# A change to a kernel

A Trainium2 kernel in raw Bass. Each change is traced through the code before it is run; then its result is given, and at the end why.

## The inputs

From the reference program:

~~~python
kernel_name = 'mk_adaln_d1_jaxref_r8_3c0ce7'
~~~

The reference program's inputs, by name, type and shape:

~~~text
L0_attn_hidden_states: float32 [1, 2048, 256]
L0_attn_in_proj_w: float32 [1024, 256]
L0_attn_conv_w: float32 [512, 1, 4]
L0_attn_conv_b: float32 [512]
L0_attn_x_proj_w: float32 [160, 512]
L0_attn_dt_proj_w: float32 [512, 128]
L0_attn_dt_proj_b: float32 [512]
L0_attn_A_log: float32 [512, 16]
L0_attn_D: float32 [512]
L0_attn_out_proj_w: float32 [256, 512]
L0_ffn_gate_w: float32 [64, 256]
L0_ffn_gu_w: float32 [64, 128, 256]
L0_ffn_dp_w: float32 [64, 256, 64]
L0_ffn_sh_gate_w: float32 [64, 256]
L0_ffn_sh_up_w: float32 [64, 256]
L0_ffn_sh_down_w: float32 [256, 64]
L0_ffn_sh_gate1_w: float32 [1, 256]
L0_c: float32 [1, 256]
L0_wmod: float32 [256, 1536]
~~~

## The kernel

This version passes the check below. Parts that the changes do not touch are left out, as marked.

~~~python
from contextlib import ExitStack
import concourse.bass as bass
from concourse import mybir
P = 128
def adaln_mamba_moe(nc, x_in, in_proj, conv_w, conv_b, x_proj, dt_proj, dt_b, a_log, d_skip,
                    out_proj, router, pair_w, cond, wmod, out):
    fp32 = mybir.dt.float32
    bf16 = mybir.dt.bfloat16
    i32 = mybir.dt.int32
    ALU = mybir.AluOpType
    ACT = mybir.ActivationFunctionType
    AX = mybir.AxisListType
    L, H = x_in.shape
    KH = H // P
    DB = conv_b.shape[1]
    TAPS = conv_w.shape[2]
    N = a_log.shape[2]
    R = dt_proj.shape[0]
    E = router.shape[2] - 1
    PAIRS = pair_w.shape[0]
    T = 512
    CH = L // T
    TT = T // P
    EPS = 1e-5
    BODIES = 8
    SLOTS = 4
    HALVES = 2
# ... lines 28 to 37 left out
    ROUND = PIECES + DB
    FREE = 1
    ctx = ExitStack()
    with ctx:
        def sb(name, shape, dt=fp32):
            return ctx.enter_context(nc.sbuf_tensor(name, shape, dt))
        def sem(name):
            return ctx.enter_context(nc.semaphore(name))
# ... lines 46 to 48 left out
        w_xp = sb("w_xp", [P, DB, R + 2 * N])
        w_dt = sb("w_dt", [R, DB * P])
        b_dt = sb("b_dt", [P, DB])
        a_neg = sb("a_neg", [P, DB, N])
        d_sk = sb("d_sk", [P, DB])
        w_out = sb("w_out", [P, DB, H])
        w_rt = sb("w_rt", [P, KH, E + 1])
        ident = sb("ident", [P, P])
        zeros_bf = sb("zeros_bf", [P, T], bf16)
        c_col = sb("c_col", [P, KH])
        c_th = sb("c_th", [P, KH])
# ... lines 60 to 68 stand in the diff
        x_mid = [sb(f"x_mid{i}", [P, TT, H]) for i in range(2)]
        stats = sb("stats", [P, 2 * TT, 6])
        mean_var = sb("mean_var", [P, 2 * TT, 2])
# ... lines 72 to 78 left out
        z_gate = sb("z_gate", [P, DB, T])
        dt = [sb(f"dt{i}", [P, DB, T]) for i in range(2)]
        dtu = sb("dtu", [P, DB, T])
        y = sb("y", [P, DB, T])
        dt_low = sb("dt_low", [R, T])
# ... lines 84 to 90 stand in the diff
        states = sb("states", [P, HALVES, DB, T])
        prod = sb("prod", [P, 2, 2, T])
        carry = sb("carry", [P, DB, N])
        w_gu = sb("w_gu", [P, SLOTS, GU])
        w_down = sb("w_down", [P, SLOTS, H])
        w_rep = sb("w_rep", [P, SLOTS, T])
        d_diag = w_rep[:, :, 0:P]
# ... lines 98 to 102 left out
        o_fm = tmp_b[:, 0:KH, :]
# ... lines 104 to 112 left out
        bank = [ctx.enter_context(nc.psum_tensor(f"bank{i}", [P, T], fp32)) for i in range(8)]
        gate_ps, up_ps, out_ps = bank[0:2], bank[2], bank[4:6]
        b_ps = bank[3]
        b_ps_first = bank[5]
        def b_in_psum(p, i):
            return p == 0 or not (isinstance(i, int) and i == 0)
        def b_bank(p):
            return b_ps_first if p == 0 else b_ps
# ... lines 121 to 126 stand in the diff
            if in_seam(p, i, c, e):
                return bank[5] if p == 1 else bank[3]
            if p == 0:
                return bank[6 + e]
            return bank[1] if i == 0 and e == 0 else bank[6]
# ... lines 132 to 135 left out
        def piece_bank(index):
            if index < PIECES:
                b = (index - KH) % DB if index < KH + DB else index - KH - DB - 1
                return bank[(6, 7, 2, 3)[b]] if KH <= index < KH + DB or KH + DB < index < PIECES - 1 \
                    else bank[5 if index in (1, PIECES - 1) else 4]
            if index < ROUND + PIECES:
                return bank[4]
            return bank[4] if index % ROUND >= PIECES and index % 2 else bank[7]
# ... lines 144 to 148 left out
        logits_ps, w_ps = bank[3], bank[5]
        after_logits = logits_ps[:, 0:TT * (E + 1)].rearrange("p (t e) -> p t e", e=E + 1)
        e_val, sh_th = after_logits[:, :, 0:E], after_logits[:, :, E:E + 1]
# ... lines 152 to 157 stand in the diff
        dve_setup = sem("dve_setup")
        dve_setup_steps = sem("dve_setup_steps")
        silu_c_th = sem("silu_c_th")
        silu_c_rep = sem("silu_c_rep")
        mod_ready = sem("mod_ready")
        setup_done = sem("setup_done")
# ... lines 164 to 169 stand in the diff
        dve_post = sem("dve_post")
        xn_ready = sem("xn_ready")
        xn2_ready = sem("xn2_ready")
        xn2T_ready = sem("xn2T_ready")
        piece_ready = sem("piece_ready")
        piece_read = sem("piece_read")
# ... lines 176 to 182 left out
        u_th_ready = sem("u_th_ready")
        u_ready = sem("u_ready")
        y_started = sem("y_started")
        bc_written = sem("bc_written")
        dt_ready = sem("dt_ready")
        dtu_first = sem("dtu_first")
        dtu_ready = sem("dtu_ready")
        b_arrived = [sem(f"b_arrived{i}") for i in range(HALVES)]
        c_arrived = [sem(f"c_arrived{i}") for i in range(HALVES)]
        b_ps_ready = sem("b_ps_ready")
# ... lines 193 to 227 left out
            eng.wait_ge(signal, value)
            eng.sem_inc(waits_passed, 1)
        SA, CA, GA, SB, CB, GB = range(6)
# ... lines 231 to 238 stand in the diff
            return slice(0, SH) if is_shared(j) else slice(0, P)
        def at_quarters(eng, p, quarter, piece):
            for k in range(QUARTERS):
                quarter(k // SLOTS, k % SLOTS)
                piece(k)
        @block.sync
# ... lines 245 to 264 stand in the diff
                    .then_inc(x_arrived, 16)
            def write_bc(c):
                sp.wait_ge(piece_read, KH + 2 if c == 0 else reads(c * ROUND + PIECES))
                sp.dma_start(bc_dram[c % 2], bc_low[:]).then_inc(bc_written, 16)
            def load_b(p, i, hf):
                before, body = (p - 1, BODIES - 1) if isinstance(i, int) and i == 0 else (p, i - 1)
                if before > 0 and b_in_psum(before, body):
                    wait_alone(sp, b_ps_ready, b_copies(before, body, hf))
                else:
                    wait_alone(sp, dbu_done[hf], (i + p * BODIES) * 2 + FREE)
                sp.dma_start(b_rep[:, hf, :], bc_dram[p % 2][bass.ds(i * HALVES + hf, 1), :].to_broadcast([P, T])) \
                    .then_inc(b_arrived[hf], 16)
            def load_c(p, i, hf):
                wait_alone(sp, prod_done[hf], (i + p * BODIES) * SLOTS + FREE)
                sp.dma_start(c_repl[:, hf, :],
                             bc_dram[p % 2][bass.ds(i * HALVES + hf + N, 1), :].to_broadcast([P, T])) \
                    .then_inc(c_arrived[hf], 16)
            def load_gate_up(m, j, s):
                if not isinstance(j, int) or j >= SLOTS:
                    sp.wait_ge(up_ready, j - SLOTS + m * PAIRS + 1)
                elif m > 0:
                    sp.wait_ge(up_ready, m * PAIRS - (SLOTS - j) % SLOTS)
                else:
                    sp.wait_ge(conv_ready, 2 * DB)
                sp.dma_start(w_gu[:, s, :], pair_w[bass.ds(j, 1), :, 0:GU].rearrange("a p n -> (a p) n")) \
                    .then_inc(gu_arrived[s], 16)
            def load_down(m, j, s, before):
                wait_alone(sp, pair_done[s], m * LOADS[s] + before + FREE)
                sp.dma_start(w_down[:, s, :], pair_w[bass.ds(j, 1), :, GU:].rearrange("a p n -> (a p) n")) \
                    .then_inc(down_arrived[s], 16)
            def load_routing(m, j, s):
                for e in range(2):
                    sp.dma_start(w_rep[64 * e:64 * e + 64, s, :],
                                 w_dram[m % 2][bass.ds(j * 2 + e, 1), :].to_broadcast([64, T])) \
                        .then_inc(wrep_arrived[s], 16)
            def store(m):
                sp.wait_ge(out_ready, (m + 1) * (TT // 2))
# ... lines 302 to 314 stand in the diff
                    loaded = p > 0 and i == 0
                    if scan and c == 0 and not loaded:
                        load_b(p, i, 1)
                    elif scan and c == 2 and not (isinstance(i, int) and i == BODIES - 1):
                        load_b(p, i + 1, 0)
                    if moe and isinstance(i, int) and i == 1 and c == 0:
                        sp.wait_ge(w_written, 16 * (m + 1))
                        for j in range(SLOTS):
                            load_routing(m, j, j)
                    if scan and c % 2 == 0 and not loaded:
                        load_c(p, i, c // 2)
                    if moe and not (isinstance(i, int) and i <= 1):
# ... lines 327 to 348 left out
                if p + 1 < CH:
                    sp.wait_ge(bc_written, 16 * (p + 2))
# ... lines 351 to 360 left out
            sp.wait_ge(stored, 16 * CH + FREE)
            sp.wait_ge(w_written, 16 * CH)
            sp.wait_ge(bc_written, 16 * CH)
        @block.gpsimd
        def _(pool):
            for signal in prod_done + carry_saved:
                pool.sem_inc(signal, FREE)
            nc.gpsimd.memset(ident[:], 0.0).then_inc(ident_ready, 1)
            pool.wait_ge(ident_ready, 1)
            nc.gpsimd.affine_select(out=ident[:], in_=ident[:], compare_op=ALU.not_equal, fill=1.0, base=0,
                                    pattern=[[-1, P]], channel_multiplier=1).then_inc(ident_ready, 1)
            def make_dtu(p):
# ... lines 373 to 375 left out
                for half in range(1 if p == 0 else 0, 2):
                    blocks = slice(2 * half, 2 * half + 2)
                    pool.wait_ge(dt_ready, p * DB + 2 * half + 2)
                    nc.gpsimd.tensor_tensor(dtu[:, blocks, :], dt[p % 2][:, blocks, :], u[:, blocks, :],
                                            ALU.mult).then_inc(dtu_ready, 1)
            def quarter(p, i, c):
# ... lines 382 to 386 left out
                for e in range(2):
                    d = 2 * r + e
                    pool.wait_ge(scan_done, g * 2 * SLOTS + 2 * c + e + 1 + 2 * FREE)
                    nc.gpsimd.tensor_tensor(prod[:, r, e, :], states[:, hf, d, :], c_repl[:, hf, :],
                                            ALU.mult).then_inc(prod_done[hf], 1)
# ... lines 392 to 394 left out
                    if p > 0:
                        pool.wait_ge(y_started, p)
                        pool.wait_ge(prod_done[hf], g * SLOTS + d + 1 + FREE)
                        nc.gpsimd.tensor_tensor(y[:, d, :], y[:, d, :], prod[:, r, e, :],
                                                ALU.add).then_inc(acc_done, 1)
            def shared_inputs(i):
                pool.wait_ge(b_arrived[1], (i + 1) * 16)
                pool.wait_ge(scan_done, i * 2 * SLOTS + 2 * FREE)
                nc.gpsimd.tensor_tensor(d_bu_shared[:], dtu[:, 2:4, :],
                                        b_rep[:, 1:2, :].to_broadcast([P, 2, T]), ALU.mult) \
# ... lines 405 to 418 stand in the diff
                for c in range(SLOTS):
# ... lines 420 to 425 stand in the diff
                    for c in range(SLOTS):
# ... lines 427 to 434 stand in the diff
                    .then_inc(done, 1)
            def gate_piece(p, k):
                if 1 <= k < 1 + DB:
                    b = k - 1
                    index = p * ROUND + PIECES + b
                    if b == 0:
                        if p > 0:
                            sca.wait_ge(attn_ready, p * (TT // 2))
                    sca.wait_ge(piece_ready, index + 1)
                    nc.scalar.activation(tmp_c[:, b, :], piece_bank(index)[:], ACT.Tanh, scale=0.5) \
                        .then_inc(z_ready, 1)
            def pre_piece(c, k):
                first = c * ROUND
# ... lines 448 to 451 left out
                for b in range(DB):
                    _, tap_slot, _, tanh_slot, _ = conv_slots(c, b)
                    ps = piece_bank(first + KH + b)
                    if k == tanh_slot:
                        sca.wait_ge(conv_ready, c * DB + b + 1)
                        nc.scalar.activation(tmp_b[:, b, :], ps[:], ACT.Tanh).then_inc(u_th_ready, 1)
                for b in range(DB):
                    _, tap_slot, _, tanh_slot, _ = conv_slots(c, b)
                    ps = piece_bank(first + KH + b)
                    if k == tap_slot:
                        sca.wait_ge(piece_ready, first + KH + b + 1)
# ... lines 463 to 465 left out
                        nc.scalar.activation(ps[:], ps[:], ACT.Identity, bias=b_conv[:, b:b + 1],
                                             scale=w_conv[:, b, TAPS - 1:TAPS]).then_inc(tap_ready, 1)
                if 6 <= k < 6 + KH:
                    index = first + k - 6
                    sca.wait_ge(piece_ready, index + 1)
                    modulate(h_attn, piece_bank(index), CA, SA, k - 6, piece_read)
                elif k == 18:
                    index = first + KH + DB
                    sca.wait_ge(piece_ready, index + 1)
                    nc.scalar.activation(dt_low[:], piece_bank(index)[:], ACT.Copy).then_inc(piece_read, 1)
                elif 20 <= k < 20 + DB:
                    b = k - 20
                    index = first + KH + DB + 1 + b
                    sca.wait_ge(piece_ready, index + 1)
                    nc.scalar.activation(dt[c % 2][:, b, :], piece_bank(index)[:], ACT.Identity,
                                         bias=b_dt[:, b:b + 1]).then_inc(piece_read, 1)
                elif k == 25:
# ... lines 483 to 485 left out
                    sca.wait_ge(piece_ready, index + 1)
                    nc.scalar.activation(bc_low[:], piece_bank(index)[0:2 * N, :], ACT.Copy) \
                        .then_inc(piece_read, 1)
            def softplus(c):
                sca.wait_ge(piece_read, reads(c * ROUND + PIECES))
# ... lines 491 to 494 left out
            def start_y(p):
                sca.wait_ge(gated, p * DB)
                sca.wait_ge(u_ready, (p + 1) * DB)
                for b in range(DB):
                    last = nc.scalar.activation(y[:, b, :], u[:, b, :], ACT.Copy, scale=d_sk[:, b:b + 1])
                last.then_inc(y_started, 1)
            def decay(p, i, c, e):
                unit = (i + p * BODIES) * 2 * SLOTS + 2 * c + e
                d = 2 * (c % 2) + e
                sca.wait_ge(scan_done, unit - da_banks(p, i, c, e) + 1 + 2 * FREE)
                nc.scalar.activation(da_bank(p, i, c, e)[:], dt[p % 2][:, d, :], ACT.Exp,
# ... lines 506 to 512 stand in the diff
                nc.scalar.activation(b_bank(p)[:], b_rep[:, hf, :], ACT.Copy).then_inc(b_ps_ready, 1)
            def pair_tanh(m, j, q):
# ... lines 515 to 517 left out
                nc.scalar.activation(act[rows, q, :], gate_ps[q][rows, :], ACT.Tanh, scale=0.5).then_inc(th_ready, 1)
            def outputs(m):
                for k in range(KH):
                    sca.wait_ge(o_ready, m * KH + k + 1)
                    nc.scalar.activation(o_fm[:, k, :], out_ps[k][:], ACT.Copy,
                                         scale=gb_col[:, k:k + 1]).then_inc(ofm_ready, 1)
            def router(p, k):
# ... lines 525 to 531 left out
                elif k == 2:
# ... lines 533 to 538 left out
            def first_chunk():
                def take_conv(b):
                    ps = piece_bank(KH + b)
                    sca.wait_ge(piece_ready, KH + b + 1)
                    if b == 0:
                        sca.wait_ge(hist_saved, 1)
                    nc.scalar.activation(u_raw[:, b, TAPS - 1:], ps[:], ACT.Copy).then_inc(u_raw_ready, 1)
# ... lines 546 to 566 stand in the diff
                sca.wait_ge(piece_ready, KH + DB + 2)
                nc.scalar.activation(bc_low[:], piece_bank(PIECES - 1)[0:2 * N, :], ACT.Copy).then_inc(piece_read, 1)
                for b in range(DB):
                    sca.wait_ge(piece_ready, KH + DB + 2 + b + 1)
                    nc.scalar.activation(dt[0][:, b, :], piece_bank(KH + DB + 1 + b)[:], ACT.Softplus,
                                         bias=b_dt[:, b:b + 1]).then_inc(dt_ready, 1)
# ... lines 573 to 584 stand in the diff
                    return p + 1 < CH and k in (AHEAD if moe else AHEAD_FIRST)
                def quarter(i, c):
                    if scan and moe and i == 0:
                        if c == 0:
                            decay(p, 0, 2, 1)
                        elif c == 1:
                            decay(p, 0, 3, 0)
                            decay(p, 0, 3, 1)
                        elif c == 3:
                            first_decay(1, 0)
                        return
                    if scan and not (runs_ahead(i * SLOTS + c - 1) or moe and i == 1 and c == 0):
                        first_decay(i, c)
                    if moe and i > 0:
                        pair_tanh(m, (i - 1) * SLOTS + c, c % 2)
                    if scan:
                        decay(p, i, c, 1)
# ... lines 602 to 611 stand in the diff
                    sca.wait_ge(dt_ready, DB)
                at_quarters(sca, p, quarter, piece)
                late = list(range(PAIRS - LATE, PAIRS)) if moe else []
                for j in late[:1]:
                    pair_tanh(m, j, j % 2)
                if p + 1 < CH:
                    softplus(p + 1)
                    nc.scalar.activation(c_th[:], c_th[:], ACT.Exp)
                for j in late[1:3]:
                    pair_tanh(m, j, j % 2)
                if p + 1 < CH:
# ... lines 623 to 625 left out
                    start_y(p + 1)
                    decay(p + 1, 0, 0, 1)
# ... lines 628 to 633 stand in the diff
                        modulate(h_moe, bank[6 + k], CB, SB, k, moe_ready)
                if p + 1 < CH:
                    sca.wait_ge(moe_ready, p * KH + 1)
                    decay(p + 1, 0, 1, 1)
                    if moe:
                        sca.wait_ge(inter_ready, p * PAIRS + 1)
                    decay(p + 1, 0, 2, 0)
                if moe:
                    outputs(m)
        @block.vector
        def _(dve):
            v = nc.vector
            def steps(counted, base):
                count = [base]
                def step(ins):
                    ins.then_inc(counted, 1)
                    count[0] += 1
                def sync():
                    dve.wait_ge(counted, count[0])
                return step, sync
            step, sync = steps(dve_setup_steps, 0)
# ... lines 655 to 663 left out
            def norm_root(step, sync, first, end):
                cols = slice(first, end)
# ... lines 666 to 682 left out
            def norm_apply(dst, src, first, ready):
                for t in range(TT):
                    last = v.tensor_scalar(dst[:, t, :], src[:, t, :], mean_var[:, first + t, 0:1],
                                           rstd[:, first + t:first + t + 1], ALU.subtract, ALU.mult)
                last.then_inc(ready, 1)
            def setup():
# ... lines 689 to 693 left out
                step(v.memset(carry[:], 0.0))
                step(v.memset(u_raw[:, :, T:T + TAPS - 1], 0.0))
                step(v.memset(w_tok[:], 0.0))
                step(v.memset(ones[:], 1.0))
                dve.wait_ge(silu_c_th, 1)
                step(v.scalar_tensor_tensor(c_col[:], c_th[:], 1.0, c_col[:], ALU.add, ALU.mult))
                sync()
                step(v.tensor_scalar(c_col[:], c_col[:], 0.5, None, ALU.mult))
                sync()
                for k in range(KH):
                    last = v.tensor_scalar(c_rep[:, k, :], ones[:], c_col[:, k:k + 1], None, ALU.mult)
                last.then_inc(silu_c_rep, 1)
            def setup_attention():
                dve.wait_ge(mod_ready, 1)
                v.tensor_copy(mod_col[:, SA * KH:SA * KH + KH], gate_ps[0][:, SA * KH:SA * KH + KH])
# ... lines 709 to 740 stand in the diff
                if 1 <= k < 1 + DB:
                    b = k - 1
                    dve.wait_ge(z_ready, p * DB + b + 1)
                    v.scalar_tensor_tensor(z_gate[:, b, :], tmp_c[:, b, :], 1.0,
                                           piece_bank(p * ROUND + PIECES + b)[:], ALU.add, ALU.mult) \
                        .then_inc(z_read, 1)
            def pre_piece(c, k):
                for b in range(DB):
# ... lines 749 to 755 stand in the diff
                    _, _, conv_slot, _, u_slot = conv_slots(c, b)
                    ps = piece_bank(c * ROUND + KH + b)
                    if k == conv_slot and c != 1:
                        dve.wait_ge(tap_ready, c * DB + b + 1)
                        for tap in range(TAPS - 1):
                            ins = v.scalar_tensor_tensor(ps[:], u_raw[:, b, tap:tap + T], w_conv[:, b, tap:tap + 1],
                                                         ps[:], ALU.mult, ALU.add)
# ... lines 763 to 767 left out
            def inputs(p, i, c):
# ... lines 769 to 776 left out
                    return
                in_psum = b_in_psum(p, i)
# ... lines 779 to 785 stand in the diff
                v.tensor_tensor(d_bu[:, r], dtu[:, 2 * r:2 * r + 2, :],
                                b_row.to_broadcast([P, 2, T]), ALU.mult) \
                    .then_inc(dbu_done[hf], 1)
            def unit(p, i, c, e):
# ... lines 790 to 798 left out
                v.tensor_tensor_scan(states[:, hf, d, :], da_bank(p, i, c, e)[:], d_input[:, e, :],
                                     carry[:, d, bass.ds(i * HALVES + hf, 1)], ALU.mult, ALU.add) \
# ... lines 801 to 806 left out
            def pair_up(m, j, q):
# ... lines 808 to 811 left out
                v.tensor_tensor(gate_ps[q][rows, :], act[rows, q, :], up, ALU.mult).then_inc(product_ready, 1)
            def pair_weigh(m, j, s, arrivals):
# ... lines 814 to 819 left out
                v.tensor_tensor(inter[rows, q, :], gate_ps[q][rows, :], w_rep[rows, s, :], ALU.mult).then_inc(inter_ready, 1)
# ... lines 821 to 827 left out
            def gating(p):
# ... lines 829 to 833 left out
                for b in range(DB):
                    v.scalar_tensor_tensor(tmp_c[:, b, :], bank[b][:] if p == 0 else y[:, b, :], 0.5,
                                           z_gate[:, b, :], ALU.mult, ALU.mult).then_inc(gated, 1)
            def next_stats(c):
                dve.wait_ge(xn_ready, c)
                dve.wait_ge(x_arrived, (c + 1) * 16)
                norm_stats(post_step, post_sync, x_tok[c % 3], TT)
            def residual(p):
# ... lines 842 to 844 left out
                for k in range(TT // 2):
                    tiles = slice(2 * k, 2 * k + 2)
                    dve.wait_ge(attn_ready, p * (TT // 2) + k + 1)
                    v.tensor_tensor(x[:, tiles, :], bank[6 + k][:].rearrange("p (t h) -> p t h", h=H),
                                    x_tok[p % 3][:, tiles, :], ALU.add).then_inc(x_free, 1)
# ... lines 850 to 858 left out
            def router(p, k):
                if k == 0:
# ... lines 861 to 867 left out
                    v.tensor_scalar(neg_max[:], top8[:, :, 0], -1.0, None, ALU.mult).then_inc(negmax_ready, 1)
# ... lines 869 to 872 left out
                elif k == 1:
# ... lines 874 to 882 left out
                    for t in range(TT):
                        last = v.tensor_scalar(w_tok[:, t, 0:E], e_val[:, t, :], e_sum[:, t:t + 1], 0.5,
                                               ALU.mult, ALU.mult)
# ... lines 886 to 890 left out
            def first_chunk():
                def conv(b):
                    dve.wait_ge(tap_ready, b + 1)
                    ps = piece_bank(KH + b)
                    for tap in range(TAPS - 1):
                        ins = v.scalar_tensor_tensor(ps[:], u_raw[:, b, tap:tap + T], w_conv[:, b, tap:tap + 1],
                                                     ps[:], ALU.mult, ALU.add)
                        if tap < TAPS - 2:
                            pre_step(ins)
# ... lines 900 to 909 stand in the diff
                norm_stats(pre_step, pre_sync, x_tok[0], TT)
# ... lines 911 to 932 stand in the diff
                scan, moe = p < CH, p > 0
                m = p - 1
                def quarter(i, c):
                    pair = moe and not (isinstance(i, int) and i == 0)
# ... lines 937 to 942 stand in the diff
                        unit(p, i, c, 1)
                    elif not scan:
# ... lines 945 to 948 left out
                    elif i == 0:
# ... lines 950 to 952 left out
                        elif c < SLOTS - 1:
# ... lines 954 to 1012 left out
                if p + 2 < CH:
                    dve.wait_ge(piece_ready, (p + 1) * ROUND + KH)
                    norm_apply(x_norm_in, x_tok[(p + 2) % 3], TT, xn_ready)
            finish(CH - 1)
        @block.tensor
        def _(pe):
            mm = nc.tensor.matmul
            def setup():
                for signal in pair_done + summed:
                    pe.sem_inc(signal, FREE)
                pe.wait_ge(zeros_ready, 1)
# ... lines 1024 to 1043 stand in the diff
                last.then_inc(mod_ready, 1)
            def piece_free(index):
                done = index - pieces_in_flight(index)
# ... lines 1047 to 1049 left out
                if KH <= last < KH + DB:
                    pe.wait_ge(u_ready, c * DB + last - KH + 1)
                elif last >= PIECES:
                    pe.wait_ge(z_read, c * DB + last - PIECES + 1)
                else:
                    pe.wait_ge(piece_read, reads(done))
            def in_proj_piece(index, b):
# ... lines 1057 to 1060 left out
                last.then_inc(piece_ready, 1)
            def gate_piece(p, k):
                if k < DB:
                    in_proj_piece(p * ROUND + PIECES + k, DB + k)
            def pre_piece(c, k):
                first = c * ROUND
                if 5 <= k < 5 + KH:
# ... lines 1068 to 1070 left out
                    pe.wait_ge(xn_ready, c + 1)
# ... lines 1072 to 1074 left out
                    last.then_inc(piece_ready, 1)
                for b in range(DB):
                    if k == conv_slots(c, b)[0]:
                        if b == 0:
                            pe.wait_ge(piece_read, reads(first + KH))
# ... lines 1080 to 1088 left out
                if k in (17, 23):
# ... lines 1090 to 1092 left out
                    dst = piece_bank(index)[:] if k == 17 else piece_bank(index)[0:2 * N, :]
                    for b in range(DB):
                        pe.wait_ge(u_ready, c * DB + b + 1)
                        last = mm(dst, w_xp[:, b, rows], u[:, b, :], start=(b == 0), stop=(b == DB - 1))
                    last.then_inc(piece_ready, 1)
                elif 19 <= k < 19 + DB:
# ... lines 1099 to 1101 left out
                    pe.wait_ge(piece_read, reads(first + KH + DB + 1))
                    mm(piece_bank(index)[:], w_dt[:, b * P:(b + 1) * P], dt_low[:], start=True, stop=True) \
                        .then_inc(piece_ready, 1)
# ... lines 1105 to 1148 left out
            def sum_states(i, c):
                hf, r = c // 2, c % 2
                pe.wait_ge(prod_done[hf], i * SLOTS + 2 * r + 2 + FREE)
                for e in range(2):
                    last = mm(bank[2 * r + e][:], ident[:], prod[:, r, e, :], start=False, stop=False,
                              skip_group_check=True)
# ... lines 1155 to 1165 left out
            def attn_out(p):
                if p == 0:
                    pe.wait_ge(w_out_gated, 1)
# ... lines 1169 to 1193 left out
            def router(p, k):
# ... lines 1195 to 1204 left out
            def first_chunk():
                def project(b, rows, dst):
                    return mm(dst, w_xp[:, b, rows], u[:, b, :], start=(b == 0), stop=(b == DB - 1))
                for kh in range(KH):
                    pe.wait_ge(xn_ready, 1)
                    for t in range(TT):
                        last = nc.tensor.transpose(piece_bank(kh)[:, t * P:(t + 1) * P],
                                                   x_norm_in[:, t, kh * P:(kh + 1) * P], ident[:])
                    last.then_inc(piece_ready, 1)
                pe.wait_ge(piece_read, KH)
                pe.wait_ge(conv_in, 16 * 3)
                for b in range(DB):
                    for kh in range(KH):
                        last = mm(piece_bank(KH + b)[:], w_in[:, kh, b * P:(b + 1) * P], h_attn[:, kh, :],
# ... lines 1219 to 1225 stand in the diff
                    low_done = project(b, slice(0, R), low)
                    if b == DB - 1:
                        low_done.then_inc(piece_ready, 1)
# ... lines 1229 to 1248 stand in the diff
                def quarter(i, c):
                    if moe and not (isinstance(i, int) and i == 0):
                        t = (c + 1) % SLOTS
# ... lines 1252 to 1255 left out
                def piece(k):
                    if moe:
# ... lines 1258 to 1264 left out
                        router(m, k)
                        if k == 1:
                            keep_busy(w_ps, 6)
                        elif k == SLOTS:
                            pe.wait_ge(w_fm_ready, p)
                            if scan:
                                pe.wait_ge(z_read, (p + 1) * DB)
# ... lines 1272 to 1277 stand in the diff
                        gate_piece(p, k)
                    if p + 1 < CH:
                        pre_piece(p + 1, k - 1)
                at_quarters(pe, p, quarter, piece)
                if not moe:
                    sum_states(BODIES - 1, SLOTS - 1)
                    keep_busy(bank[4], 14)
                last = PAIRS - 1
                if moe:
# ... lines 1287 to 1290 left out
                if scan:
# ... lines 1292 to 1309 left out
def kernel(**inputs):
# ... lines 1311 to 1316 left out
    def cols(a):
# ... lines 1318 to 1320 left out
    E, I2, H = gu.shape
# ... lines 1322 to 1354 left out
~~~

## The check

Each version is built for the chip and then run in the instruction-level simulator with its race detector on. The run must end, and the outputs must be finite and agree with the reference within bounds. A version can fail by a data race, a semaphore race, a deadlock, NaN or inf, wrong values, a read of memory that it has not written, or a refusal by the build. The simulator fills memory that was never written with NaN and refuses most reads of bytes that still belong to an earlier tile. The race detector takes semaphore waits and drains, with what follows from them, as order. Queue order serves between TensorE's matmuls and transposes, except in the row-tile case below; on another engine it does not order a compute instruction's write after an earlier compute instruction's read, whatever the distance. It also counts as data races, when nothing orders them, two engines on one PSUM bank and 32-partition quadrant, reads included; two matmuls from different row tiles of one tiling mode into one bank and quadrant; and two Pool instructions in which different Q7 cores both read or both write the same 16 partitions, the cores being counted from each operand's start partition. A wait on an engine's compute instruction covers its earlier compute instructions. Most reads of SBUF or PSUM bytes last written under another tensor's name are refused, padding included.

## Change 1, to the kernel above

~~~diff
--- before.py
+++ after.py
@@ -60,9 +60,9 @@
         c_rep = sb("c_rep", [P, KH, P])
         ones = sb("ones", [P, P])
         mod_col = sb("mod_col", [P, 6 * KH])
-        ga_row = sb("ga_row", [P, 1, H])
-        gb_col = sb("gb_col", [P, KH])
-        gb_tmp = sb("gb_tmp", [P, KH])
+        g_row = sb("g_row", [P, 1, H + KH])
+        g_tmp = sb("g_tmp", [P, 1, H + KH])
+        gb_col = g_row[:, 0, H:H + KH]
         x_tok = [sb(f"x_tok{i}", [P, TT, H]) for i in range(3)]
         x_norm = sb("x_norm", [P, TT, H])
         x_norm_in = sb("x_norm_in", [P, TT, H])
@@ -84,7 +84,6 @@
         bc_low = sb("bc_low", [2 * N, T])
         tmp_b = sb("tmp_b", [P, DB, T])
         tmp_c = sb("tmp_c", [P, DB, T])
-        ga_tmp = z_gate[:, 0:1, 0:H]
         b_rep = sb("b_rep", [P, HALVES, T])
         c_repl = sb("c_repl", [P, HALVES, T])
         d_bu = sb("d_bu", [P, 2, 2, T])
@@ -121,6 +120,8 @@
         def b_copies(p, i, hf):
             before = 0 if p == 0 else BODIES + (p - 1) * (BODIES - 1) - 1
             return (before + i) * HALVES + hf + 1
+        def b_loads(g, hf):
+            return g + hf
         def in_seam(p, i, c, e):
             return p > 0 and i == 0 and (c, e) in ((0, 0), (0, 1), (1, 0))
         def da_bank(p, i, c, e):
@@ -152,6 +153,7 @@
         out_t_ps = (bank[0], bank[2])
         cond_in = sem("cond_in")
         conv_in = sem("conv_in")
+        a_in = sem("a_in")
         weights_in = sem("weights_in")
         waits_passed = sem("waits_passed")
         ident_ready = sem("ident_ready")
@@ -164,6 +166,7 @@
         w_out_gated = sem("w_out_gated")
         zeros_ready = sem("zeros_ready")
         a_ready = sem("a_ready")
+        skip_diag_ready = sem("skip_diag_ready")
         x_arrived = sem("x_arrived")
         x_free = sem("x_free")
         dve_pre = sem("dve_pre")
@@ -231,8 +234,8 @@
         def col(j, k):
             return mod_col[:, j * KH + k:j * KH + k + 1]
         def wmod_sb(k):
-            return (y, dtu)[k][:].rearrange("p d t -> p (d t)")[:, 0:6 * H]
-        NLOAD = 16 * (KH + 7)
+            return (y, tmp_b)[k][:].rearrange("p d t -> p (d t)")[:, 0:6 * H]
+        NLOAD = 16 * (KH + 6)
         def is_shared(j):
             return isinstance(j, int) and j == PAIRS - 1
         def rows_of(j):
@@ -245,20 +248,14 @@
         def _(sp):
             sp.sem_inc(stored, FREE)
             sp.dma_start(c_col[:], cond).then_inc(cond_in, 16)
+            sp.dma_start(a_neg[:], a_log).then_inc(a_in, 16)
             sp.dma_start(x_tok[0][:], x_in[0:T, :].rearrange("(t p) h -> p t h", p=P)).then_inc(x_arrived, 16)
             for k in range(KH):
                 sp.dma_start(wmod_sb(k)[:, 0:2 * H], wmod[:, k, 0:2 * H]).then_inc(cond_in, 16)
             for dst, src in [(w_conv, conv_w), (b_conv, conv_b), (w_in, in_proj)]:
                 sp.dma_start(dst[:], src).then_inc(conv_in, 16)
-            for dst, src in [(w_xp, x_proj), (w_dt, dt_proj), (b_dt, dt_b), (a_neg, a_log), (d_sk, d_skip)]:
-                sp.dma_start(dst[:], src).then_inc(weights_in, 16)
-            for k in range(KH):
-                sp.dma_start(wmod_sb(k)[:, 2 * H:], wmod[:, k, 2 * H:]).then_inc(weights_in, 16)
-            for dst, src in [(w_out, out_proj), (w_rt, router)]:
-                sp.dma_start(dst[:], src).then_inc(weights_in, 16)
             def load_x(c):
-                if c >= 2:
-                    sp.wait_ge(x_arrived, c * 16)
+                sp.wait_ge(x_arrived, c * 16)
                 if c >= 3:
                     sp.wait_ge(x_free, (c - 2) * (TT // 2))
                 sp.dma_start(x_tok[c % 3][:], x_in[bass.ts(c, T), :].rearrange("(t p) h -> p t h", p=P)) \
@@ -302,13 +299,18 @@
                 sp.dma_start(out[bass.ts(m, T), :].rearrange("(t p) h -> p t h", p=P), x_mid[m % 2][:]) \
                     .then_inc(stored, 16)
             load_x(1)
+            for dst, src in [(w_xp, x_proj), (w_dt, dt_proj), (b_dt, dt_b), (d_sk, d_skip)]:
+                sp.dma_start(dst[:], src).then_inc(weights_in, 16)
+            for k in range(KH):
+                sp.dma_start(wmod_sb(k)[:, 2 * H:], wmod[:, k, 2 * H:]).then_inc(weights_in, 16)
+            for dst, src in [(w_out, out_proj), (w_rt, router)]:
+                sp.dma_start(dst[:], src).then_inc(weights_in, 16)
             write_bc(0)
             for p in range(CH + 1):
                 m = p - 1
                 scan, moe = p < CH, p > 0
                 if p == 0:
                     sp.wait_ge(bc_written, 16)
-                    load_b(0, 0, 0)
                 if p + 2 < CH:
                     load_x(p + 2)
                 def quarter(i, c):
@@ -405,14 +407,15 @@
                     .then_inc(dbu_shared, 1)
             pool.wait_ge(ident_ready, 2)
             pool.wait_ge(dve_setup, 1)
+            pool.wait_ge(xn_ready, 2)
+            pool.wait_ge(weights_in, NLOAD)
+            for b in range(DB):
+                nc.gpsimd.tensor_scalar(d_diag[:, b, :], ident[:], d_sk[:, b:b + 1], None, ALU.mult) \
+                    .then_inc(skip_diag_ready, 1)
             for b in range(DB):
                 for tap in range(TAPS - 1):
                     nc.gpsimd.tensor_scalar(conv_diag(b, tap), ident[:], w_conv[:, b, tap:tap + 1], None, ALU.mult) \
                         .then_inc(diag_ready, 1)
-            pool.wait_ge(setup_done, 1)
-            pool.wait_ge(weights_in, NLOAD)
-            nc.gpsimd.tensor_tensor(w_out[:], w_out[:], ga_row[:].to_broadcast([P, DB, H]), ALU.mult) \
-                .then_inc(w_out_gated, 1)
             make_dtu(0)
             pool.wait_ge(dtu_ready, 1)
             for i in range(BODIES):
@@ -420,6 +423,10 @@
                     if c == 1:
                         shared_inputs(i)
                     quarter(0, i, c)
+                    if i == 1 and c == SLOTS - 1:
+                        pool.wait_ge(setup_done, 1)
+                        nc.gpsimd.tensor_tensor(w_out[:], w_out[:], g_row[:, :, 0:H].to_broadcast([P, DB, H]),
+                                                ALU.mult).then_inc(w_out_gated, 1)
             for p in range(1, CH):
                 make_dtu(p)
                 for i in range(BODIES):
@@ -427,8 +434,12 @@
                         quarter(p, i, c)
         @block.scalar
         def _(sca):
+            sca.wait_ge(a_in, 16)
+            nc.scalar.activation(a_neg[:], a_neg[:], ACT.Exp).then_inc(a_ready, 1)
             sca.wait_ge(cond_in, 16 * (KH + 1))
             nc.scalar.activation(c_th[:], c_col[:], ACT.Tanh, scale=0.5).then_inc(silu_c_th, 1)
+            sca.wait_ge(silu_c_rep, 1)
+            nc.scalar.activation(c_th[:], c_th[:], ACT.Silu)
             sca.wait_ge(dve_setup, 1)
             def modulate(dst, ps, cj, sj, k, done):
                 nc.scalar.activation(dst[:, k, :], ps[:], ACT.Identity, bias=col(sj, k), scale=col(cj, k)) \
@@ -506,7 +517,7 @@
                                      scale=a_neg[:, d, bass.ds(i * HALVES + c // 2, 1)]).then_inc(da_ready, 1)
             def copy_b(p, i, hf):
                 g = i + p * BODIES
-                sca.wait_ge(b_arrived[hf], (g + 1) * 16)
+                sca.wait_ge(b_arrived[hf], b_loads(g, hf) * 16)
                 sca.wait_ge(dbu_done[1 - hf], (g + hf) * 2 + FREE)
                 if p > 0 and i == 1 and hf == 0:
                     sca.wait_ge(wtok_ready, p)
@@ -546,21 +557,20 @@
                     sca.wait_ge(u_raw_ready, b + 1)
                     nc.scalar.activation(ps[:], ps[:], ACT.Identity, bias=b_conv[:, b:b + 1],
                                          scale=w_conv[:, b, TAPS - 1:TAPS]).then_inc(tap_ready, 1)
-                def tanh_u(b):
+                def silu_u(b):
                     sca.wait_ge(conv_ready, b + 1)
-                    nc.scalar.activation(tmp_b[:, b, :], piece_bank(KH + b)[:], ACT.Tanh).then_inc(u_th_ready, 1)
+                    nc.scalar.activation(u[:, b, :], piece_bank(KH + b)[:], ACT.Silu, scale=2.0).then_inc(u_ready, 1)
                 for kh in range(KH):
                     sca.wait_ge(piece_ready, kh + 1)
                     modulate(h_attn, piece_bank(kh), CA, SA, kh, piece_read)
                 take_conv(0)
                 take_conv(1)
+                for b in range(2, DB):
+                    silu_u(b - 2)
+                    take_conv(b)
+                silu_u(DB - 2)
+                silu_u(DB - 1)
                 sca.wait_ge(weights_in, NLOAD)
-                nc.scalar.activation(a_neg[:], a_neg[:], ACT.Exp).then_inc(a_ready, 1)
-                for b in range(2, DB):
-                    tanh_u(b - 2)
-                    take_conv(b)
-                tanh_u(DB - 2)
-                tanh_u(DB - 1)
                 nc.scalar.activation(c_th[:], c_th[:], ACT.Softplus)
                 sca.wait_ge(piece_ready, KH + DB + 1)
                 nc.scalar.activation(dt_low[:], piece_bank(KH + DB)[:], ACT.Copy).then_inc(piece_read, 1)
@@ -573,12 +583,11 @@
                 sca.wait_ge(dt_ready, DB)
                 sca.sem_inc(piece_read, DB)
             first_chunk()
-            sca.wait_ge(setup_done, 1)
             for p in range(CH + 1):
                 scan, moe = p < CH, p > 0
                 m = p - 1
                 def first_decay(i, c):
-                    if c % 2 == 0 and b_in_psum(p, i):
+                    if c % 2 == 0 and b_in_psum(p, i) and (p > 0 or i > 0 or c > 0):
                         copy_b(p, i, c // 2)
                     decay(p, i, c, 0)
                 def runs_ahead(k):
@@ -602,10 +611,10 @@
                 def piece(k):
                     if scan and runs_ahead(k):
                         first_decay((k + 1) // SLOTS, (k + 1) % SLOTS)
+                    if scan:
+                        gate_piece(p, k)
                     if moe:
                         router(m, k)
-                    if scan:
-                        gate_piece(p, k)
                     if p + 1 < CH:
                         pre_piece(p + 1, k - 1)
                 if not moe:
@@ -628,6 +637,8 @@
                     decay(p + 1, 0, 1, 0)
                 for j in late[3:]:
                     pair_tanh(m, j, j % 2)
+                if p == 0:
+                    sca.wait_ge(setup_done, 1)
                 if scan:
                     for k in range(KH):
                         sca.wait_ge(xn2T_ready, p * KH + k + 1)
@@ -709,32 +720,26 @@
                 step(v.tensor_scalar(mod_col[:, CA * KH:CA * KH + KH], gate_ps[0][:, CA * KH:CA * KH + KH],
                                      1.0, None, ALU.add))
                 sync()
+                dve.wait_ge(a_ready, 1)
+                step(v.tensor_scalar(a_neg[:], a_neg[:], -1.0, None, ALU.mult))
                 dve.wait_ge(conv_in, 16 * 3)
                 step(v.tensor_scalar(w_conv[:], w_conv[:], 0.5, None, ALU.mult))
                 step(v.tensor_scalar(b_conv[:], b_conv[:], 0.5, None, ALU.mult))
                 sync()
                 dve.sem_inc(dve_setup, 1)
             def setup_rest():
-                dve.wait_ge(a_ready, 1)
-                dve.wait_ge(ident_ready, 2)
-                for b in range(DB):
-                    step(v.tensor_scalar(d_diag[:, b, :], ident[:], d_sk[:, b:b + 1], None, ALU.mult))
-                step(v.tensor_scalar(a_neg[:], a_neg[:], -1.0, None, ALU.mult))
                 dve.wait_ge(mod_ready, 2)
-                step(v.tensor_copy(mod_col[:, SB * KH:], gate_ps[0][:, SB * KH:6 * KH]))
-                step(v.tensor_copy(ga_row[:, 0, :], gate_ps[1][:, 0:H]))
+                raw = gate_ps[1][:, 0:H + KH].rearrange("p (a h) -> p a h", a=1)
+                cols = gate_ps[1][:, H + KH:H + 3 * KH]
+                step(v.tensor_scalar(g_tmp[:], raw, 0.0, 2.0, ALU.is_ge, ALU.mult))
                 sync()
-                step(v.tensor_scalar(mod_col[:, CB * KH:CB * KH + KH], mod_col[:, CB * KH:CB * KH + KH],
-                                     1.0, None, ALU.add))
-                g_col = mod_col[:, GB * KH:GB * KH + KH]
-                for g, tmp, dst in ((ga_row[:], ga_tmp, ga_row[:]), (g_col, gb_tmp[:], gb_col[:])):
-                    step(v.tensor_scalar(tmp, g, 0.0, 2.0, ALU.is_ge, ALU.mult))
-                    sync()
-                    step(v.scalar_tensor_tensor(dst, g, -1.0, g, ALU.mult, ALU.max))
-                    sync()
-                    step(v.tensor_scalar(dst, dst, 0.25, None, ALU.max))
-                    sync()
-                    step(v.scalar_tensor_tensor(dst, tmp, -1.0, dst, ALU.add, ALU.mult))
+                step(v.scalar_tensor_tensor(g_row[:], g_tmp[:], -1.0, raw, ALU.add, ALU.mult))
+                step(v.tensor_copy(mod_col[:, SB * KH:SB * KH + KH], cols[:, 0:KH]))
+                step(v.tensor_scalar(mod_col[:, CB * KH:CB * KH + KH], cols[:, KH:2 * KH], 1.0, None, ALU.add))
+                sync()
+                step(v.tensor_scalar(g_row[:], g_row[:], 0.25, None, ALU.max))
+                sync()
+                step(v.scalar_tensor_tensor(g_row[:], g_tmp[:], -1.0, g_row[:], ALU.add, ALU.mult))
                 sync()
                 dve.sem_inc(setup_done, 1)
             def gate_piece(p, k):
@@ -749,7 +754,7 @@
                     _, _, conv_slot, _, u_slot = conv_slots(c, b)
                     ps = piece_bank(c * ROUND + KH + b)
                     if k == u_slot:
-                        dve.wait_ge(u_th_ready, c * DB + b + 1)
+                        dve.wait_ge(u_th_ready, (c - 1) * DB + b + 1)
                         v.scalar_tensor_tensor(u[:, b, :], tmp_b[:, b, :], 1.0, ps[:], ALU.add, ALU.mult) \
                             .then_inc(u_ready, 1)
                 for b in range(DB):
@@ -779,7 +784,7 @@
                 if r == 0 and in_psum:
                     dve.wait_ge(b_ps_ready, b_copies(p, i, hf))
                 elif r == 0:
-                    dve.wait_ge(b_arrived[hf], (g + 1) * 16)
+                    dve.wait_ge(b_arrived[hf], b_loads(g, hf) * 16)
                 b_row = b_bank(p)[:].rearrange("p (a t) -> p a t", a=1) if in_psum else b_rep[:, hf:hf + 1, :]
                 if p > 0 or i > 0 or c > 1:
                     dve.wait_ge(scan_done, g * 2 * SLOTS + 2 * c - 2 + 2 * FREE)
@@ -900,10 +905,6 @@
                             pre_sync()
                         else:
                             ins.then_inc(conv_ready, 1)
-                def silu(b):
-                    dve.wait_ge(u_th_ready, b + 1)
-                    v.scalar_tensor_tensor(u[:, b, :], tmp_b[:, b, :], 1.0, piece_bank(KH + b)[:], ALU.add, ALU.mult) \
-                        .then_inc(u_ready, 1)
                 dve.wait_ge(dve_setup_steps, 4)
                 v.tensor_copy(u_raw[:, :, 0:TAPS - 1], u_raw[:, :, T:T + TAPS - 1]).then_inc(hist_saved, 1)
                 dve.wait_ge(x_arrived, 16)
@@ -911,22 +912,17 @@
                 norm_root(pre_step, pre_sync, TT, 2 * TT)
                 norm_apply(x_norm_in, x_tok[0], TT, xn_ready)
                 setup_attention()
-                conv(0)
-                conv(1)
-                for b in range(2, DB):
-                    silu(b - 2)
-                    conv(b)
-                silu(DB - 2)
-                silu(DB - 1)
                 dve.wait_ge(xn_ready, 1)
                 dve.wait_ge(x_arrived, 2 * 16)
                 norm_stats(pre_step, pre_sync, x_tok[1], TT)
-                setup_rest()
                 norm_root(pre_step, pre_sync, TT, 2 * TT)
+                dve.wait_ge(piece_ready, KH)
+                norm_apply(x_norm_in, x_tok[1], TT, xn_ready)
+                for b in range(DB):
+                    conv(b)
+                dve.wait_ge(u_ready, 2)
                 dve.wait_ge(dt_ready, 2)
                 v.tensor_tensor(dtu[:, 0:2, :], dt[0][:, 0:2, :], u[:, 0:2, :], ALU.mult).then_inc(dtu_first, 1)
-                dve.wait_ge(piece_ready, KH)
-                norm_apply(x_norm_in, x_tok[1], TT, xn_ready)
             setup()
             first_chunk()
             for p in range(CH + 1):
@@ -937,6 +933,8 @@
                     j = (i - 1) * SLOTS + c
                     if not moe:
                         inputs(p, i, c)
+                        if i == 0 and c == 1:
+                            setup_rest()
                         if i > 0 or c > 0:
                             beside(i * SLOTS + c - 1)
                         unit(p, i, c, 0)
@@ -1024,20 +1022,21 @@
                 keep_busy(bank[7], 8)
                 pe.wait_ge(cond_in, 16 * (KH + 1))
                 pe.wait_ge(silu_c_rep, 1)
-                modulation(SA, GA).then_inc(mod_ready, 1)
+                modulation(gate_ps[0], SA, GA).then_inc(mod_ready, 1)
                 keep_busy(bank[7], 8)
                 pe.wait_ge(ident_ready, 2)
             def keep_busy(ps, count):
                 for _ in range(count):
                     mm(ps[:], zeros_bf[:, 0:P], zeros_bf[:], start=True, stop=True)
-            def modulation(first, end):
+            def modulation(dst, first, end):
                 for j in range(first * KH, end * KH):
                     for k in range(KH):
-                        last = mm(gate_ps[0][:, j:j + 1], wmod_sb(k)[:, j * P:(j + 1) * P], c_rep[:, k, 0:1],
-                                  start=(k == 0), stop=(k == KH - 1))
+                        last = mm(dst[:, j - first * KH:j - first * KH + 1], wmod_sb(k)[:, j * P:(j + 1) * P],
+                                  c_rep[:, k, 0:1], start=(k == 0), stop=(k == KH - 1))
                 return last
-            def modulation_rows():
-                modulation(GB, 6)
+            def modulation_rest():
+                modulation(gate_ps[1][:, H:], GB, 6)
+                modulation(gate_ps[1][:, H + 2 * KH:], CB, CB + 1)
                 for k in range(KH):
                     last = mm(gate_ps[1][:, 0:H], c_rep[:, k, :], wmod_sb(k)[:, GA * H:(GA + 1) * H],
                               start=(k == 0), stop=(k == KH - 1))
@@ -1219,7 +1218,6 @@
                                   start=(kh == 0), stop=(kh == KH - 1))
                     last.then_inc(piece_ready, 1)
                 pe.wait_ge(weights_in, NLOAD)
-                pe.wait_ge(dve_setup, 1)
                 low, bc = piece_bank(KH + DB)[:], piece_bank(PIECES - 1)[0:2 * N, :]
                 for b in range(DB):
                     pe.wait_ge(u_ready, b + 1)
@@ -1229,20 +1227,23 @@
                     bc_done = project(b, slice(R, R + 2 * N), bc)
                     if b == DB - 1:
                         bc_done.then_inc(piece_ready, 1)
-                    elif b < DB - 2:
-                        modulation(SB + b, SB + b + 1)
-                    else:
-                        modulation_rows()
+                modulation(gate_ps[1][:, H + KH:], SB, SB + 1)
                 pe.wait_ge(piece_read, KH + 1)
                 for b in range(DB):
                     mm(piece_bank(KH + DB + 1 + b)[:], w_dt[:, b * P:(b + 1) * P], dt_low[:], start=True, stop=True) \
                         .then_inc(piece_ready, 1)
+                pe.wait_ge(piece_read, KH + 2)
+                pe.wait_ge(dve_setup_steps, 4)
+                mm(b_bank(0)[:], ones[0:1, :], bc_low[0:1, :], start=True, stop=True).then_inc(b_ps_ready, 1)
+                modulation_rest()
             setup()
             first_chunk()
-            pe.wait_ge(setup_done, 1)
-            pe.wait_ge(piece_read, KH + 2 + DB)
-            for b in range(DB):
-                mm(bank[b][:], d_diag[:, b, :], u[:, b, :], start=True, stop=False, skip_group_check=True)
+            def open_first_sums():
+                pe.wait_ge(setup_done, 1)
+                pe.wait_ge(skip_diag_ready, DB)
+                pe.wait_ge(piece_read, KH + 2 + DB)
+                for b in range(DB):
+                    mm(bank[b][:], d_diag[:, b, :], u[:, b, :], start=True, stop=False, skip_group_check=True)
             for p in range(CH + 1):
                 scan, moe = p < CH, p > 0
                 m = p - 1
@@ -1272,6 +1273,8 @@
                             open_sums(out_ps)
                             if not scan:
                                 keep_busy(bank[7], 14)
+                    if not moe and k == 1:
+                        open_first_sums()
                     if not moe and k > 0:
                         sum_states((k - 1) // SLOTS, (k - 1) % SLOTS)
                     if scan:
~~~

### Trace

1. The hunks in order:
   - g_row and g_tmp [P,1,H+KH] replace ga_row and gb_tmp; gb_col becomes a view of g_row.
   - The alias ga_tmp in z_gate goes.
   - b_loads is added.
   - Semaphores a_in and skip_diag_ready are added.
   - wmod_sb(1) moves from dtu to tmp_b, and NLOAD becomes 16*(KH+6).
   - SP: a_log is loaded early, the weights go after load_x(1), load_x waits for every c, and load_b(0,0,0) goes.
   - Pool: d_diag moves here, and the w_out gating moves to i=1, c=3.
   - ACT: early Exp of a_neg, a Silu on c_th, copy_b counts, silu_u in place of tanh_u, no first copy_b, gate_piece before router, setup_done waited for later.
   - DVE: a_neg is negated in setup_attention, setup_rest is rewritten and moved to p=0, i=0, c=1, the u_th_ready count shifts, and first_chunk is reordered.
   - PE: modulation into gate_ps[1], a ones matmul into bank[5], open_first_sums at k=1.

2. Do the load counts still agree? The weights list has 4 + KH + 2 = KH+6 transfers, which is NLOAD. a_in gets one DMA and is awaited at 16. `load_x(1)` waits for x_arrived 16, given by the DMA of x_tok[0] issued before it. Closed.

3. Does `b_loads(g, hf)` = g + hf match the loads? For hf=0 the first load is body 1: g=1 gives 1. At i=7 it gives 7. At p=1, i=0, g=8 there must be 8: seven loads in chunk 0 plus the next chunk's first, whose issue lies in the left-out lines. For hf=1, g=0 gives 1, the load at c=0. Pool's `(i + 1) * 16` on b_arrived[1] agrees. `load_b(0,1,0)` waits for dbu_done[0] >= 3, met by body 0, and b_rep[:,0] has no earlier writer. Closed.

4. Who supplies B for body 0, half 0? `mm(b_bank(0)[:], ones[0:1, :], bc_low[0:1, :], ...)` broadcasts row 0, the row that bc_dram row i*HALVES+hf = 0 held. The operands are [1,128] and [1,512], and the output is 512 fp32, one bank. bank[5] is also piece_bank(PIECES-1), read by ACT into bc_low with the (KH+2)th piece_read; `pe.wait_ge(piece_read, KH + 2)` orders both. ones precedes c_rep on DVE, and PE has waited for silu_c_rep. b_ps_ready becomes 1 = b_copies(0,0,0). ACT skips only (0,0), and its next copy waits for dbu_done[0] >= 3, so PE's and ACT's increments are ordered through DVE's wait. No race here.

5. Is the modulation layout right? GB goes to columns H..H+KH, SB to H+KH, CB to H+2KH, and GA to 0..H. With H=256 and KH=2, taken here as an example, that ends at 262 of 512 columns. Each column's group closes before the next start, so the `has_written` clearing that the Trainium skill describes in its PSUM page spoils no open sum. raw is GA then GB, and cols is SB then CB, as setup_rest reads them. g_tmp is 0 or 2; (g_tmp-1)*raw is |raw|, then max 0.25, then the sign again, with a sync between dependent steps. It is the old arithmetic. Each DVE instruction has one PSUM tensor.

6. Does tmp_b lose wmod too early? silu_u now writes u, so tmp_b is next written by the tanh of chunk 1. That waits for conv_ready of chunk 1; DVE skips its conv with `c != 1`, and conv_diag feeds the conv instead. The PE work of chunk 1 is queued after modulation_rest, so its completion covers those reads. y is first rewritten by start_y(1), after gated. dtu no longer holds wmod, so make_dtu needs no setup_done. The hidden conv lines for chunk 1 are not guessed at further.

7. Is silu_u equal? The conv weights and bias are halved, so ps is conv/2 and Silu(2*ps) is conv*sigmoid(conv); the old form (tanh+1)*ps is the same. The u_th_ready count then starts at chunk 1, hence (c-1)*DB+b+1. u_ready gets its first four increments from ACT and later ones from DVE, whose first follows a later ACT tanh. PE waits for all four u_ready before the dt matmuls overwrite banks 6, 7, 2 and 3.

8. c_th: Silu waits for silu_c_rep, which covers DVE's read of c_th. The later Softplus follows ACT's wait on piece_ready, whose PE work waited for piece_read KH, later on ACT than Silu. Ordered.

9. a_neg: DMA, a_in, Exp, a_ready, DVE multiply, sync, dve_setup; ACT waits for dve_setup before any decay. Closed.

10. Can the first sums deadlock? PE at k=1 waits for setup_done. DVE reaches setup_rest after the units of c=0 and inputs(0,0,1), which need dtu from Pool. Pool waits for xn_ready 2, weights_in and dt_ready; none needs setup_done. mod_ready 2 comes from PE's first_chunk. ACT's gate_piece at k=1 needs PE's gate piece from k=0, queued before the wait. sum_states(0,0) follows open_first_sums in the same piece call. No cycle.

11. Which waits went? PE's dve_setup guarded gate_ps[0]; modulation now writes bank[1], unused before, and bank[0] is rewritten only after setup_done. piece_read KH+2+DB moved behind the k=0 gate piece; that piece uses bank[4], whose reader dt_low is covered by the waits for KH+1 and KH+2. ACT's setup_done precedes the first use of SB, CB and gb_col. DVE reads bank[1] while decays of p=0 use banks 6 and 7 and B uses bank[5]: no shared bank.

12. DVE first_chunk: norm_stats of x_tok[1] waits for xn_ready 1 before reusing its columns, and norm_apply waits for piece_ready KH before overwriting x_norm_in. ACT's order take_conv 0, 1, silu 0, take_conv 2 matches conv 0..3. `dve.wait_ge(u_ready, 2)` orders ACT's u before dtu.

13. Pool: d_diag reads ident after ident_ready 2 and d_sk after weights_in; PE waits for skip_diag_ready DB. The w_out gating waits for setup_done, and weights_in was awaited before; attn_out(0) waits for w_out_gated. ACT's gate_piece before router needs PE only through piece k-1, and ACT's router of k-1 is already issued, so the printed lines show no cycle.

14. Space grows by 264 floats, 1056 bytes a partition; the total cannot be formed from the printed lines.

15. No fault was found. The riskiest new access is the ones matmul into bank[5], closed by `pe.wait_ge(piece_read, KH + 2)`. The residual risk is hidden uses of tmp_b and the space total. The forecast is a pass.

Verdict before the run: it passes the check (chance of passing: 82 in 100).

### Result

The version passed the check. It also gave the right result on a Trainium2 chip.

## Why change 1 passed

A near version failed with a data race:

~~~text
RaceCondition: Single-core race (core 0)
WRITE(dtu) without proper synchronization with prior op READ(dtu) which is PE instruction #59, but this WRITE is only synchronized with PE instructions through #56.
Prior Instruction I-7263 :  PE Matmult out=[dt.float32@bank1_set+256:[[512, 128], [1, 1]]] in=[dt.float32@c_rep_set+128:[[256, 128], [1, 1]], dt.float32@dtu_set+1280:[[2048, 128], [1, 128]]] start_tensor_calc=False stop_tensor_calc=True tile_size=(128, 128) tile_position=(0, 0) 
[cut]
~~~

From that version to this one:

~~~diff
--- before.py
+++ after.py
@@ -235,5 +235,5 @@
             return mod_col[:, j * KH + k:j * KH + k + 1]
         def wmod_sb(k):
-            return (y, dtu)[k][:].rearrange("p d t -> p (d t)")[:, 0:6 * H]
+            return (y, tmp_b)[k][:].rearrange("p d t -> p (d t)")[:, 0:6 * H]
         NLOAD = 16 * (KH + 6)
         def is_shared(j):
~~~

The easiest place to break is the home of the late modulation weights. `modulation_rest()` now ends PE's `first_chunk`, still reading `wmod_sb(1)`, while setup_rest() has moved into the scan.

The near version kept the k = 1 half of those weights in dtu. Its message names a PE read at `dtu_set+1280` into `bank1_set+256`. With KH = 2 and H = 256 that is j = 10, the first GB column group, k = 1. The message does not print the writer. Element 1280 lies in dtu[:, 2:4, :], so the likely writer is Pool's make_dtu(0). It waits for dt_ready, which orders it behind the dt matmuls but not behind modulation_rest.

The earlier kernel also used dtu. There Pool's `pool.wait_ge(setup_done, 1)` stood before make_dtu(0), and setup_rest(), with `dve.wait_ge(mod_ready, 2)`, stood before DVE's dtu product. Both protections moved later.

The passing version uses `(y, tmp_b)[k]`. `silu_u` writes u directly, so the first chunk's printed code no longer writes tmp_b. Chunk 1's tanh in pre_piece follows ACT's gate_piece, whose wait for `piece_ready` covers PE work queued after modulation_rest. The exact tanh slot is left out.

The rule, from the check: a compute instruction's write must be ordered after an earlier compute instruction's read by waits or drains and what follows from them.

The trace in hindsight. The forecast was right. Step 6 decided it: it saw that "dtu no longer holds wmod, so make_dtu needs no setup_done", and tested the first rewrites of tmp_b and y.

Step 14 is false: "264 floats, 1056 bytes". The old tensors held 256 + 2 + 2 = 260 floats and the new ones hold 2 × 258 = 516. Growth is 256 floats, 1024 bytes a partition.

Step 6 leaned on left-out lines for chunk 1's conv_ready. ACT's printed gate_piece wait at k = 1 gives the order without them, for tanh slots from 0 on. Step 3 left the next chunk's first load to unprinted lines, and step 10 rested partly on unprinted waits. The pass settles the space doubt of step 14 and those ordering doubts for this run.

To carry over. When a wait that guarded a scratch alias moves later, list every reader still queued on the old contents and the first writer of each half of the host buffer, then check that a remaining wait links them or that the alias has moved to a buffer free that long.
